# A change to a kernel

A Trainium2 kernel in raw Bass. Each change is traced through the code before it is run; then its result is given, and at the end why.

## The inputs

From the reference program:

~~~python
kernel_name = 'mk_lm_tower_d1_tok_ids768_r4_295233'
~~~

The reference program's inputs, by name, type and shape:

~~~text
x: int32 [32, 256]
mask_BS_i1_0: int32 [32, 256]
L0_tok_emb_word: float32 [8000, 192]
L0_tok_emb_pos: float32 [1024, 192]
L0_tok_emb_ln_s: float32 [192]
L0_tok_emb_ln_b: float32 [192]
L0_tok_Wq: float32 [4, 192, 192]
L0_tok_bq: float32 [4, 192]
L0_tok_Wk: float32 [4, 192, 192]
L0_tok_bk: float32 [4, 192]
L0_tok_Wv: float32 [4, 192, 192]
L0_tok_bv: float32 [4, 192]
L0_tok_Wo: float32 [4, 192, 192]
L0_tok_bo: float32 [4, 192]
L0_tok_ln1_s: float32 [4, 192]
L0_tok_ln1_b: float32 [4, 192]
L0_tok_W1: float32 [4, 192, 768]
L0_tok_b1: float32 [4, 768]
L0_tok_W2: float32 [4, 768, 192]
L0_tok_b2: float32 [4, 192]
L0_tok_ln2_s: float32 [4, 192]
L0_tok_ln2_b: float32 [4, 192]
L0_attn_W_attn: float32 [192, 576]
L0_attn_b_attn: float32 [576]
L0_attn_W_proj: float32 [192, 192]
L0_attn_b_proj: float32 [192]
L0_ffn_gate_weight: float32 [16, 192]
L0_ffn_Wg: float32 [16, 768, 192]
L0_ffn_Wu: float32 [16, 768, 192]
L0_ffn_Wd: float32 [16, 192, 768]
L0_ffn_Ws_g: float32 [384, 192]
L0_ffn_Ws_u: float32 [384, 192]
L0_ffn_Ws_d: float32 [192, 384]
~~~

## The kernel

This version passes the check below. Parts that the changes do not touch are left out, as marked.

~~~python
import numpy as np
import concourse.bass as bass
from concourse import mybir
from collections import namedtuple
from contextlib import ExitStack
F32 = mybir.dt.float32
BF16 = mybir.dt.bfloat16
I32 = mybir.dt.int32
ALU = mybir.AluOpType
ACT = mybir.ActivationFunctionType
AX = mybir.AxisListType.X
P = 128
D = 192
DC = 96
NH = 12
DH = 16
S = 256
W = 64
T = S // P
FF = 768
FC = FF // P
FS = 384
FSC = FS // P
E = 16
# ... lines 25 to 34 stand in the diff
BAND_COLS = [(0, 0, 192), (192, 64, 192)]
CAUSAL_Q = [(0, 0, 128), (128, 0, 256)]
CAUSAL_K = [(0, 0, 256), (256, 128, 128)]
SCOLS = 384
# ... lines 39 to 43 left out
Plan = namedtuple("Plan", "input qk proj v h1 up res stats mean center norm")
TOK_PLAN = Plan(input=1, qk=3, proj=2, v=6, h1=8, up=9, res=1, stats=2, mean=2, center=3, norm=4)
CAUSAL_PLAN = Plan(input=0, qk=1, proj=2, v=12, h1=10, up=12, res=2, stats=3, mean=4, center=5, norm=6)
LAG = 2
def constants():
    def cols(ranges, fn):
        m = np.zeros((P, SCOLS), np.float32)
        for t, (c, f0, w) in enumerate(ranges):
# ... lines 52 to 56 left out
    masks = np.stack([
# ... lines 58 to 76 left out
    same = (r[:, None] // seg == r[None, :] // seg)
    before = same & (r[:, None] < r[None, :])
# ... lines 79 to 88 left out
def wait_apart(eng, sem, value, held, held_value):
    eng.lower_val(value)
    eng.wait_ge(held, held_value)
    eng.wait_ge(sem, value)
class Semaphores:
# ... lines 94 to 98 left out
    def lift(self, sems):
        for s in sems:
            self.nc.sync.sem_inc(s, 1)
        self.nc.all_engine_barrier()
# ... lines 103 to 106 left out
class Phase:
    def __init__(self, sems, counts, tag, lifted):
        self.n, self.lifted = counts, lifted
        self.sem = {k: [sems(f"{tag}_{k}{s}") for s in ST] for k in counts}
        sems.lift([x for k in lifted for x in self.sem[k]])
    def value(self, key, it, k=None):
        n = self.n[key]
        return it * n + ((n if k is None else k) + (key in self.lifted))
    def wait(self, eng, key, s, it, k=None):
        assert k != 0 or key in self.lifted, key
        eng.wait_ge(self.sem[key][s], self.value(key, it, k))
    def wait_apart(self, eng, key, s, it, k, held, held_value):
        wait_apart(eng, self.sem[key][s], self.value(key, it, k), held, held_value)
    def inc(self, ins, key, s):
        ins.then_inc(self.sem[key][s], 16 if key in ("h_in", "am_in", "h_st", "x_st", "y_st", "s_st") else 1)
def build(nc, a, out, B, L, V):
    ctx = ExitStack()
    with ctx:
        N = B * S
        NT = N // P
        PAIRS = B // NST
        NIT = L * PAIRS
        CAP = N // E * 2
        hbuf = nc.dram_tensor("hbuf", [(L + 1) * N + NST * S, D], F32, kind="Internal").ap()
# ... lines 131 to 133 left out
        ids_d = nc.dram_tensor("ids_d", [E, CAP], I32, kind="Internal").ap()
# ... lines 135 to 138 left out
def embed(nc, a, hbuf, am_d, B, V, HROWS):
    N = B * S
    NT = N // P
    G = 4
# ... lines 143 to 145 left out
    with ExitStack() as ctx:
        sb = lambda name, shape, dt: ctx.enter_context(nc.sbuf_tensor("emb_" + name, shape, dt))
        sem = Semaphores(nc)
# ... lines 149 to 156 left out
        mv = [sb(f"mv{u}", [P, G, 2], F32) for u in range(2)]
        ve = [sb(f"ve{u}", [P, G], F32) for u in range(2)]
        half = sb("half", [P, G], F32)
        rstd = [sb(f"rstd{u}", [P, G], F32) for u in range(2)]
# ... lines 161 to 171 left out
        def _(sp):
# ... lines 173 to 179 left out
            for g in range(STEPS):
                sp.wait_ge(z_ok, g + 1)
                rows = hbuf[g * G * P:(g + 1) * G * P, :]
                sp.dma_start(rows.rearrange("(t p) d -> p t d", p=P), z[g % 2][:]).then_inc(z_out[g % 2], 16)
                if g == 0:
                    rows = hbuf[HROWS:HROWS + G * P, :]
                    sp.dma_start(rows.rearrange("(t p) d -> p t d", p=P), z[0][:]).then_inc(z_out[0], 16)
# ... lines 187 to 190 left out
        def _(pool):
            nc.gpsimd.memset(half[:], -0.5).then_inc(const_ok, 1)
            pool.wait_ge(ids_ok, 1)
            for g in range(STEPS + PAST):
# ... lines 195 to 201 left out
                if g >= PAST:
                    u = (g - PAST) % 2
                    pool.wait_ge(var_ok, g - PAST + 1)
                    nc.gpsimd.tensor_tensor(rstd[u][:], ve[u][:], half[:], ALU.pow).then_inc(rstd_ok, 1)
        @block.vector
        def _(dve):
# ... lines 208 to 221 left out
            src = 0
            for sh in (1, 2, 4, 8, 16, 32, 64):
# ... lines 224 to 227 left out
                src = 1 - src
# ... lines 229 to 232 left out
            def moments(g):
# ... lines 234 to 243 left out
                nc.vector.tensor_scalar(ve[u][:], mv[u][:, :, 1], 1e-12, None, ALU.add).then_inc(var_ok, 1)
# ... lines 245 to 262 left out
def tower(nc, a, hbuf, am_d, xs, sd, out, B, L):
    N = B * S
    NT = N // P
    PAIRS = B // NST
    NIT = L * PAIRS
    with ExitStack() as ctx:
        sb = lambda name, shape, dt: ctx.enter_context(nc.sbuf_tensor(name, shape, dt))
        sbs = lambda name, shape, dt: [sb(f"{name}{s}", shape, dt) for s in ST]
        sem = Semaphores(nc)
        bank = [[ctx.enter_context(nc.psum_tensor(f"bank{s}{i}", [P, 512], F32)) for i in range(4)] for s in ST]
        wqkv = sb("wqkv", [DC, 2, 3 * D], F32)
        wo = sb("wo", [DC, 2, D], F32)
        w1 = sb("w1", [DC, 2, FF], F32)
# ... lines 276 to 278 left out
        b1 = sb("b1", [P, FC], F32)
        BO = 3 * D
        L1S, L1B, B2, L2S, L2B = (i * D for i in range(5))
        wide = lambda at: vec[:, at:at + D].unsqueeze(1).to_broadcast([P, T, D])
        eye = sb("eye", [P, P], F32)
# ... lines 284 to 290 stand in the diff
        kb = sb("kb", [P, NT + 2 * NST * T], F32)
        amc = sb("amc", [P, NT], F32)
        half = sb("half", [P, T], F32)
        hcur = sbs("hcur", [P, T, D], F32)
        hT = sbs("hT", [DC, 2, S], F32)
        qk = sbs("qk", [P, T, 2, NH, DH], F32)
        rem = sbs("rem", [P, T, 2, NH, DH], F32)
        vaug = sbs("vaug", [P, T, NH, 32], F32)
        stack = sbs("stack", [P, T, 2, NH, STK], BF16)
        qT = sbs("qT", [P, NH, S], BF16)
        kT = sbs("kT", [P, NH, S], BF16)
        mx = sbs("mx", [P, T, NH], F32)
        mrow = sbs("mrow", [P, T, NH, 32], BF16)
        NPT = 4
        pT = sbs("pT", [P, NPT, SCOLS], F32)
# ... lines 306 to 310 left out
        h1 = sbs("h1", [P, T, D], F32)
        hout = sbs("hout", [P, T, D], F32)
        stt = sbs("stt", [P, T, 6], F32)
        mv = sbs("mv", [P, T, 2], F32)
        ve = sbs("ve", [P, T], F32)
        rstd = sbs("rstd", [P, T], F32)
        gw = sb("gw", [DC, 2, E], F32)
        xr = sbs("xr", [P, T, XROW], F32)
        sig = sbs("sig", [P, T, E], F32)
        sT = sbs("sT", [E, S], F32)
        w_front, w_back = sem("w_front"), sem("w_back")
        c_in, c_ok, kb_ok, half_ok = sem("c_in"), sem("c_ok"), sem("kb_ok"), sem("half_ok")
        common = dict(
            h_in=16, hT_ps=1, hT=1, qk_ps=2, v_ps=1, qk=2, v=1, stk=1, fill=6, ev_v=3, ev_s=3,
            sc1=NH, mx=NH, m=1, mT_ps=3, mT=3, sc2=NH, p=NH, pv=NH, ot=1, otT_ps=2, att=1,
# ... lines 326 to 356 left out
        def pe_fill(ph, pe, F, f, bank3_key):
# ... lines 358 to 366 left out
            dst = bank[s][f % 4][:].bitcast(BF16)
            side, h0 = f // 3, (f % 3) * 4
            for j in range(4):
                for t in range(T):
# ... lines 371 to 377 stand in the diff
                ph.wait(pe, "ev_s", s, F.it)
# ... lines 379 to 387 stand in the diff
            ph.wait(pe, "m", s, F.it)
            for f in range(3):
                dst = bank[s][f][:].bitcast(BF16)
                for j in range(4):
                    for t in range(T):
                        last = nc.tensor.transpose(dst[DC:P, j * S + t * P:j * S + (t + 1) * P],
                                                   mrow[s][:, t, f * 4 + j, :], eyeb[:], tile_position=(0, DC))
                ph.inc(last, "mT_ps", s)
        def pe_scores2(ph, pe, K, h, masks, kcols):
# ... lines 397 to 401 left out
            dst = bank[s][h % 2]
            nc.tensor.matmul(dst[:, 0:SCOLS], eyeb[:], maskb[:, masks + 1, :], start=True, stop=False)
# ... lines 404 to 407 left out
        def pe_product(ph, pe, K, h, kcols):
# ... lines 409 to 413 left out
            dst = bank[s][2 + g // 2]
# ... lines 415 to 454 left out
        def pe_h1_T(ph, pe, K, src):
            ph.wait(pe, "h1", K.s, K.it)
# ... lines 457 to 477 left out
        def pe_shared_up(ph, pe, K, f):
            s = K.s
            if f == 0:
                ph.wait(pe, "h1T", s, K.it)
                for t in range(T):
                    for c in range(2):
                        last = nc.tensor.matmul(bank[s][3][:, 480 + t * E:480 + (t + 1) * E],
                                                hT[s][:, c, t * P:(t + 1) * P], gw[:, c, :],
# ... lines 486 to 491 left out
                                            hT[s][:, c, :], start=(c == 0), stop=(c == 1))
            ph.inc(last, "sh_ps", s)
        def pe_shared_down(ph, pe, K):
            s = K.s
# ... lines 496 to 502 stand in the diff
                for f in range(FSC):
                    last = nc.tensor.matmul(bank[s][3][:, t * D:(t + 1) * D],
                                            flat_pT(s)[:, (FSC + f) * S + t * P:(FSC + f) * S + (t + 1) * P],
                                            w2[:, f, :], start=(f == 0), stop=(f == FSC - 1))
            ph.inc(last, "dn_ps", s)
        def tensor_half(ph, pe, F, K):
            causal = ph is not tok
            qcols, kcols, masks = (CAUSAL_Q, CAUSAL_K, 2) if causal else (BAND_COLS, BAND_COLS, 0)
            plan, up = (CAUSAL_PLAN, pe_shared_up) if causal else (TOK_PLAN, pe_up)
            for h in range(NH + LAG):
                if K and h < NH:
                    pe_scores2(ph, pe, K, h, masks, kcols)
# ... lines 515 to 530 left out
            for h in range(NH):
# ... lines 532 to 535 left out
                if F and h == plan.v:
                    pe_v(ph, pe, F)
                if K and h == plan.h1:
                    pe_h1_T(ph, pe, K, xr if causal else h1)
# ... lines 540 to 546 stand in the diff
                for f in range(NH - plan.up, FSC if causal else FC):
                    up(ph, pe, K, f)
            if F:
                pe_maxima(ph, pe, F)
            if K:
                (pe_shared_down if causal else pe_down)(ph, pe, K)
        def scalar_half(ph, act, F, K):
            causal = ph is not tok
            plan = CAUSAL_PLAN if causal else TOK_PLAN
            for h in range(NH):
# ... lines 557 to 571 left out
            if F:
                for f in (1, 3, 5):
                    dst = (qT if f < 3 else kT)[F.s][:, (f % 3) * 4:(f % 3) * 4 + 4, :]
# ... lines 575 to 601 left out
        class Chain:
# ... lines 603 to 609 left out
            def inc(self, ins):
                self.k += 1
                ins.then_inc(self.ph.sem[self.key][self.s], 1)
            def wait(self):
                self.dve.wait_ge(self.ph.sem[self.key][self.s], self.base + self.k)
            def wait_apart(self, held, held_value):
                wait_apart(self.dve, self.ph.sem[self.key][self.s], self.base + self.k, held, held_value)
            def end(self):
                assert self.k == self.ph.n[self.key], (self.key, self.k)
# ... lines 619 to 621 left out
        def norm_mean(ch):
            s = ch.s
            ch.wait_apart(c_ok, 9)
            nc.vector.bn_aggr(mv[s][:, 0, :], stt[s][:, 0, :])
            ch.inc(nc.vector.bn_aggr(mv[s][:, 1, :], stt[s][:, 1, :]))
        def norm_var(ch, key, eps):
# ... lines 628 to 639 stand in the diff
            for t in range(T):
                last = nc.vector.scalar_tensor_tensor(x[:, t, :], x[:, t, :], mv[s][:, t, 0:1], vec[:, scale:scale + D],
                                                      ALU.subtract, ALU.mult)
            ch.inc(last)
        def norm_finish(ch, it, x, key, shift, done):
            s = ch.s
            ch.ph.wait(ch.dve, key, s, it)
            ch.wait()
            for t in range(T):
                last = nc.vector.scalar_tensor_tensor(x[:, t, :], x[:, t, :], rstd[s][:, t:t + 1], vec[:, shift:shift + D],
                                                      ALU.mult, ALU.add)
            ch.ph.inc(last, done, s)
        def dve_qk(ph, dve, F):
            s = F.s
            if F.wf is not None:
# ... lines 655 to 679 left out
        def dve_stack(ph, dve, ch, F, kbcol):
# ... lines 681 to 686 left out
            ch.link(lambda: nc.vector.tensor_tensor(flat(rem[s]), flat(qk[s]), sl(0), ALU.subtract))
            ch.link(lambda: nc.vector.tensor_copy(sl(1), flat(rem[s])))
            ch.wait()
            nc.vector.tensor_tensor(side(0)[:, :, :, 5], rem[s][:, :, 0], side(0)[:, :, :, 1], ALU.subtract)
            nc.vector.tensor_tensor(side(1)[:, :, :, 4], rem[s][:, :, 1], side(1)[:, :, :, 1], ALU.subtract)
            for w, dst, src in ((0, 2, 0), (0, 4, 0), (0, 3, 1), (1, 3, 0), (1, 5, 0), (1, 2, 1)):
                nc.vector.tensor_copy(side(w)[:, :, :, dst], side(w)[:, :, :, src])
            ph.inc(nc.vector.tensor_copy(stack[s][:, :, 1, :, DC], kbcol.unsqueeze(2).to_broadcast([P, T, NH])),
                   "stk", s)
        def dve_fill(ph, dve, F, f):
            s = F.s
            dst = (qT if f < 3 else kT)[s][:, (f % 3) * 4:(f % 3) * 4 + 4, :]
            ph.wait(dve, "fill", s, F.it, f + 1)
# ... lines 700 to 711 stand in the diff
            ph.wait(dve, "mx", s, F.it)
            ch.inc(nc.vector.tensor_scalar(mx[s][:], mx[s][:], M_FLOOR, None, ALU.max))
            ch.link(lambda: nc.vector.tensor_copy(mrow[s][:, :, :, 1], mx[s][:]))
            ch.wait()
            ph.inc(nc.vector.tensor_tensor(mrow[s][:, :, :, 2], mx[s][:], mrow[s][:, :, :, 1], ALU.subtract), "m", s)
            ch.end()
        def dve_maxima_rows(ph, dve, F):
            for f in range(3):
                ph.wait(dve, "mT_ps", F.s, F.it, f + 1)
                ph.inc(nc.vector.tensor_copy(qT[F.s][DC:P, f * 4:f * 4 + 4, :], bank[F.s][f][DC:P, :].bitcast(BF16)),
                       "mT", F.s)
        def o_tokens(s, t):
            return bank[s][1 + t][:, 0:SCOLS].rearrange("p (h d) -> p h d", d=32)
# ... lines 725 to 746 left out
        def dve_add_unkept(ph, dve, ch, K):
            s = K.s
            ch.wait()
            ph.wait(dve, "u_ps", s, K.it)
# ... lines 751 to 760 left out
        def vector_half(ph, dve, F, K):
            causal = ph is not tok
            qcols = CAUSAL_Q if causal else BAND_COLS
# ... lines 764 to 778 left out
            if K:
                bc = Chain(ph, dve, K, "bl")
# ... lines 781 to 789 left out
            for h in range(NH):
                if F:
                    dve_row_max(ph, dve, F, h, qcols)
                if K:
                    s = K.s
                    normed = xr[s][:, :, 0:D] if causal else h1[s]
                    summed = hout[s] if causal else h1[s]
                    if h == plan.res:
                        ph.wait(dve, "wo_ps", s, K.it)
                        ph.wait(dve, "hb", s, K.it, 1)
                        bc.inc(nc.vector.tensor_tensor(flat_tok(summed), bank[s][1][:, 0:2 * D], flat_tok(resid[s]), ALU.add))
                    if h == plan.stats:
                        if causal:
                            ph.wait(dve, "x_st", s, K.it, 0)
                        bc.wait()
                        norm_stats(bc, summed)
                    if h == plan.mean:
                        norm_mean(bc)
                        norm_var(bc, "var1", 1e-5 if causal else 1e-12)
                    if h == plan.center and not causal:
                        dve.wait_ge(w_back, K.wb)
# ... lines 811 to 817 stand in the diff
                dve_maxima(ph, dve, fc, F)
                dve_v(ph, dve, F)
            if F and not causal:
                dve_maxima_rows(ph, dve, F)
            if K and causal:
                s = K.s
                next_front = K._replace(it=K.it + 1)
                input_norm_begin(ph, dve, next_front)
# ... lines 826 to 832 stand in the diff
                                                   flat_pT(s)[:, f * S:(f + 1) * S], bank[s][f][:, S:2 * S], ALU.mult),
                           "sh", s)
                    if f == 0:
                        input_norm_end(ph, dve, next_front)
            if F and causal:
                dve_maxima_rows(ph, dve, F)
            if K and causal:
                s = K.s
                ph.wait(dve, "dn_ps", s, K.it)
                ph.inc(nc.vector.tensor_tensor(flat_tok(att[s]), bank[s][3][:, 0:2 * D], flat_tok(hout[s]), ALU.add), "y", s)
# ... lines 843 to 859 left out
        def pool_half(ph, pool, F, K):
# ... lines 861 to 874 left out
            if K:
                s = K.s
                ph.wait(pool, "var1", s, K.it)
                ph.inc(nc.gpsimd.tensor_tensor(rstd[s][:], ve[s][:], half[:], ALU.pow), "rstd1", s)
                if not causal:
                    pool.wait_ge(w_back, K.wb)
                    ph.wait(pool, "h1", s, K.it)
# ... lines 882 to 905 left out
        def setup_dve(dve):
            dve.wait_ge(c_in, 16 * 6)
            nc.vector.tensor_copy(eyeb[:], eye[:]).then_inc(c_ok, 1)
            nc.vector.tensor_copy(maskb[:], maskf[:]).then_inc(c_ok, 1)
            nc.vector.memset(kb[:, NT:], 0.0).then_inc(c_ok, 1)
            nc.vector.tensor_scalar(kb[:, 0:NT], kb_i[:], 0, -NEG_KEY, ALU.is_gt, ALU.mult).then_inc(kb_ok, 1)
            dve.wait_ge(kb_ok, 1)
            nc.vector.tensor_scalar(kb[:, 0:NT], kb[:, 0:NT], NEG_KEY, None, ALU.add).then_inc(c_ok, 1)
            for s in ST:
                nc.vector.memset(vaug[s][:], 0.0)
                nc.vector.memset(mrow[s][:], 0.0)
                nc.vector.memset(stack[s][:, :, :, :, DC:], 0.0).then_inc(kb_ok, 1)
            dve.wait_ge(kb_ok, 3)
            for s in ST:
# ... lines 920 to 922 left out
                nc.vector.memset(stack[s][:, :, 1, :, DC + 1:DC + 3], -1.0).then_inc(c_ok, 1)
            nc.vector.memset(ve[0][:], 1.0).then_inc(c_ok, 1)
            nc.vector.memset(ve[1][:], 1.0).then_inc(c_ok, 1)
            nc.vector.memset(rstd[0][:], 1.0).then_inc(c_ok, 1)
            dve.wait_ge(c_ok, 9)
        with nc.Block() as block:
            @block.sync
            def _(sp):
                sp.dma_start(eye[:], a["c_eye"]).then_inc(c_in, 16)
                sp.dma_start(maskf[:], a["c_masks"].rearrange("m p c -> p m c")).then_inc(c_in, 16)
# ... lines 933 to 936 left out
                def load_h(it_in, s):
                    rows = hbuf[bass.ds(it_in * (NST * S) + s * S, S), :]
# ... lines 939 to 949 left out
                def store(K):
                    s = K.s
                    tok.wait_apart(sp, "h2", s, K.it, None, c_in, 96)
                    rows = hbuf[bass.ds((K.it + PAIRS) * (NST * S) + s * S, S), :]
                    tok.inc(sp.dma_start(rows.rearrange("(t p) d -> p t d", p=P), hout[s][:]), "h_st", s)
                def load_front(l):
                    sp.dma_start(wqkv[:], a["wqkv"][bass.ds(l, 1)].rearrange("o p c n -> (o p) c n")).then_inc(w_front, 16)
                    sp.dma_start(vecf[:], a["vec"][bass.ds(l, 1), 0:4 * D].to_broadcast([P, 4 * D])).then_inc(w_front, 16)
                def load_back(l):
                    for dst, key in ((wo, "wo"), (w1, "w1"), (w2, "w2")):
                        sp.dma_start(dst[:], a[key][bass.ds(l, 1)].rearrange("o p c n -> (o p) c n")).then_inc(w_back, 16)
                    sp.dma_start(vec[:], a["vec"][bass.ds(l, 1), 4 * D:9 * D].to_broadcast([P, 5 * D])).then_inc(w_back, 16)
                    sp.dma_start(b1[:], a["b1"][bass.ds(l, 1)].rearrange("o p n -> (o p) n")).then_inc(w_back, 16)
# ... lines 963 to 991 left out
            def _(pool):
                nc.gpsimd.memset(half[:], -0.5).then_inc(half_ok, 1)
                pool.wait_ge(half_ok, 1)
                pool.wait_ge(c_ok, 9)
                token_layers(pool, pool_half)
            @block.scalar
            def _(act):
                token_layers(act, scalar_half)
            @block.vector
            def _(dve):
# ... lines 1002 to 1004 left out
            def _(pe):
                pe.wait_ge(c_ok, 9)
# ... lines 1007 to 1013 left out
        with nc.Block() as block:
            @block.sync
            def _(sp):
                sp.dma_start(gw[:], a["gw"]).then_inc(c_in, 16)
                def load_h(i, s):
                    rows = hbuf[bass.ds(i * (NST * S) + (L * N + s * S), S), :]
                    car.inc(sp.dma_start(hcur[s][:], rows.rearrange("(t p) d -> p t d", p=P)), "h_in", s)
                def sync_half(ph, sp, F, K):
# ... lines 1022 to 1026 left out
                    if K:
                        s = K.s
                        rows = bass.ds(K.it * (NST * S) + s * S, S)
                        ph.wait(sp, "sig", s, K.it)
# ... lines 1031 to 1038 left out
                for s in ST:
                    for key, n in (("h_in", PAIRS + 1), ("x_st", PAIRS), ("s_st", PAIRS), ("y_st", PAIRS)):
                        sp.wait_ge(car.sem[key][s], 16 * n + (key in car.lifted))
            @block.gpsimd
            def _(pool):
# ... lines 1044 to 1047 left out
            def _(act):
# ... lines 1049 to 1051 left out
            def _(dve):
# ... lines 1053 to 1058 left out
            def _(pe):
                pe.wait_ge(c_in, 16 * 7)
                causal_layer(pe, tensor_half, car)
def choose(nc, a, sd, ids_d, N, CAP):
    SEG = P // E
# ... lines 1064 to 1067 left out
    with ExitStack() as ctx:
        sb = lambda name, shape, dt: ctx.enter_context(nc.sbuf_tensor("sel_" + name, shape, dt))
        sem = Semaphores(nc)
        sc = sb("sc", [P, LEN], F32)
        same = sb("same", [P, P], F32)
        before = sb("before", [P, P], F32)
# ... lines 1074 to 1079 left out
        eye = sb("eye_c", [P, P], F32)
# ... lines 1081 to 1110 left out
        sem.lift([thr_ok] + idp_ok + idi_ok + ids_st)
        block = ctx.enter_context(nc.Block())
        @block.sync
        def _(sp):
            sp.dma_start(sc[:], sd.rearrange("e (s n) -> (e s) n", n=LEN)).then_inc(tab_in, 16)
            for dst, key in ((same, "c_same"), (before, "c_before"), (bits, "c_bits"), (iota, "c_iota"),
                             (partc, "c_part"), (tilec, "c_tile"), (eye, "c_eye")):
                sp.dma_start(dst[:], a[key]).then_inc(tab_in, 16)
            with sp.Fori(0, E // 2) as i:
                for u in range(2):
                    sp.wait_ge(idi_ok[u], i + 2)
                    dst = ids_d[bass.ds(i * 2 + u, 1), :].rearrange("o (h l) -> (o h) l", l=32)
                    sp.dma_start(dst, ids_i[u][:]).then_inc(ids_st[u], 16)
            for u in range(2):
                sp.wait_ge(ids_st[u], 16 * (E // 2) + 1)
        @block.vector
        def _(dve):
# ... lines 1128 to 1133 left out
            with dve.Fori(0, 30) as k:
# ... lines 1135 to 1141 left out
                nc.vector.tensor_scalar(flag[:], ps_cnt[:, 0:1], float(CAP), None, ALU.is_ge).then_inc(flag_ok, 1)
                dve.wait_ge(flag_ok, k + 1)
                nc.vector.scalar_tensor_tensor(out=thr[:], in0=cand[:], scalar=flag[:], in1=thr[:],
                                               op0=ALU.mult, op1=ALU.max).then_inc(thr_ok, 1)
# ... lines 1146 to 1153 left out
            nc.vector.tensor_tensor_scan(scan[:], ones[:], eq[:], 0.0, ALU.mult, ALU.add).then_inc(blk_in, 1)
# ... lines 1155 to 1180 left out
            def tables(i):
                for u in range(2):
                    dve.wait_ge(idp_ok[u], i + 1)
                    rows = bass.ds((i * 2 + u) * SEG, SEG)
# ... lines 1185 to 1193 left out
                nc.vector.tensor_tensor(oh_lo[1][:, :, 1, :], oh_lo[1][:, :, 0, :],
                                        tileb[:].unsqueeze(2).to_broadcast([P, NTILE, 32]), ALU.mult).then_inc(oc[1], 1)
                for u in range(2):
# ... lines 1197 to 1200 left out
                    nc.vector.tensor_scalar(oh_lo[u][:, :, 0, :], oh_lo[u][:, :, 0, :], partc[:], None,
                                            ALU.mult).then_inc(oh_ok[u], 1)
            def read_ids(i):
# ... lines 1204 to 1206 left out
                for u in range(2):
                    dve.wait_ge(if_ok[u], i + 1)
                    dve.wait_ge(ids_st[u], i * 16 + 1)
                    nc.vector.scalar_tensor_tensor(out=ids_i[u][:], in0=ps_id[u][0:32, 32:64], scalar=float(P),
                                                   in1=ids_f[u][:], op0=ALU.mult, op1=ALU.add).then_inc(idi_ok[u], 1)
# ... lines 1212 to 1217 left out
        def _(pool):
            with pool.Fori(0, E // 2) as i:
                pool.wait_ge(oc[0], i + 1)
                nc.gpsimd.tensor_tensor(oh_lo[0][:, :, 1, :], oh_lo[0][:, :, 0, :],
                                        tileb[:].unsqueeze(2).to_broadcast([P, NTILE, 32]), ALU.mult).then_inc(by_tile, 1)
        @block.tensor
        def _(pe):
# ... lines 1225 to 1257 left out
def experts(nc, a, xs, ids_d, out, N, CAP):
    G = CAP // P
    HALF = 512
    NHALF = CAP // HALF
    y_out = out.rearrange("b s d -> (b s) d")
    U = (0, 1)
    with ExitStack() as ctx:
# ... lines 1265 to 1276 stand in the diff
        ps_x = [ctx.enter_context(nc.psum_tensor(f"ps_x{i}", [P, 512], F32)) for i in range(2)]
        ps_g = [ctx.enter_context(nc.psum_tensor(f"ps_g{i}", [P, 512], F32)) for i in range(2)]
        ps_u = [ctx.enter_context(nc.psum_tensor(f"ps_u{i}", [P, 512], F32)) for i in range(2)]
        ps_y = [ctx.enter_context(nc.psum_tensor(f"ps_y{i}", [P, 512], F32)) for i in range(2)]
        eye_in = sem("x_eye")
# ... lines 1282 to 1294 stand in the diff
            sp.dma_start(eye[:], a["c_eye"]).then_inc(eye_in, 16)
            def load(e, u):
                one = bass.ds(e, 1)
                sp.dma_start(idx[u][:], ids_d[one, :].rearrange("o (p g) -> (o p) g", g=G)).then_inc(i_in[u], 16)
                for dst, key in ((wg, "ewg"), (wu, "ewu"), (wd, "ewd")):
                    sp.dma_start(dst[u][:], a[key][one].rearrange("o p c n -> (o p) c n")).then_inc(w_in[u], 16)
            for u in U:
                load(u, u)
            with sp.Fori(0, E // 2 - 1) as i:
                for u in U:
                    sp.wait_ge(y_st, (i * 2 + u + 1) * (16 * G))
                    load(i * 2 + u + 2, u)
            sp.wait_ge(y_st, 16 * G * E)
        @block.gpsimd
        def _(pool):
# ... lines 1310 to 1315 left out
            def scatter(i, u):
                if not (isinstance(i, int) and i * 2 + u == 0):
                    pool.wait_ge(y_st, (i * 2 + u) * (16 * G))
                for g in range(G):
                    if g % 2 == 0:
                        wait_apart(pool, y_ok, (i * 2 + u) * NX + (g // 2 + 2), eye_in, 16)
                    pool.indirect_dma_start(y_out, bass.IndirectOffsetOnAxis(ap=idx[u][:, g:g + 1], axis=0),
                                            yb[u][:, g, :], None, compute_op=ALU.add).then_inc(y_st, 16)
# ... lines 1324 to 1326 left out
            for u in U:
                scatter(0, u)
                gather(1, u)
            with pool.Fori(1, E // 2 - 1) as i:
                for u in U:
                    scatter(i, u)
                    gather(i + 1, u)
            for u in U:
                scatter(E // 2 - 1, u)
        @block.scalar
        def _(act):
# ... lines 1338 to 1348 stand in the diff
            with act.Fori(0, E // 2 - 1) as i:
                for u in U:
                    gates(i * 2 + u)
                    read_xT(i * 2 + (u + 1))
            gates(E - 2)
            read_xT(E - 1)
            gates(E - 1)
        @block.vector
        def _(dve):
            def read_xT(e):
# ... lines 1359 to 1368 stand in the diff
                for k in range(NX):
                    dve.wait_ge(y_ps, e * NX + k + 1)
# ... lines 1371 to 1377 stand in the diff
                for u in U:
                    hidden(i * 2 + u)
                    read_xT(i * 2 + (u + 1))
                    weigh(i * 2 + u, u)
            hidden(E - 2)
            read_xT(E - 1)
            weigh(E - 2, 0)
            hidden(E - 1)
            weigh(E - 1, 1)
        @block.tensor
        def _(pe):
            def transposes(i, u):
                e = i * 2 + u
                pe.wait_ge(g_in[u], i * (16 * G) + 16 * G)
# ... lines 1392 to 1415 stand in the diff
                for k in range(NX):
                    pe.wait_ge(y_ok, e * NX + max(k, 1))
                    for j in range(2):
                        g = 2 * k + j
                        n0, o = g * P // HALF, g * P % HALF
                        for f in range(FC):
                            last = nc.tensor.matmul(ps_y[k % 2][:, j * D:(j + 1) * D], hid[:, n0, f, o:o + P],
                                                    wd[u][:, f, :], start=(f == 0), stop=(f == FC - 1))
                    last.then_inc(y_ps, 1)
            pe.wait_ge(eye_in, 16)
            transposes(0, 0)
            with pe.Fori(0, E // 2 - 1) as i:
# ... lines 1428 to 1433 left out
            last_pair = E // 2 - 1
# ... lines 1435 to 1439 left out
def kernel(**inputs):
    import concourse.bacc as bacc
    from concourse.bass_utils import run_bass_kernel_spmd
    g = {k: np.asarray(v) for k, v in inputs.items()}
    tok = {k[len("L0_tok_"):]: v for k, v in g.items() if k.startswith("L0_tok_")}
    B = g["x"].shape[0]
    L = tok["Wq"].shape[0]
# ... lines 1447 to 1452 stand in the diff
    wo = np.concatenate([tok["Wo"], one(g["L0_attn_W_proj"])])
    w1 = np.concatenate([tok["W1"], one(np.concatenate([tr(g["L0_ffn_Ws_g"]), tr(g["L0_ffn_Ws_u"])], -1))])
    w2 = np.concatenate([tok["W2"], one(np.concatenate([tr(g["L0_ffn_Ws_d"]), z((FF - FS, D))]))])
    vec = np.concatenate([
        np.concatenate([tok[k] for k in ("bq", "bk", "bv", "bo", "ln1_s", "ln1_b", "b2", "ln2_s", "ln2_b")], -1),
        one(np.concatenate([g["L0_attn_b_attn"], g["L0_attn_b_proj"], z(5 * D)]))])
    b1 = np.concatenate([tok["b1"], z((1, FF))]).reshape(L + 1, FC, P)
    arrays = {
# ... lines 1461 to 1468 stand in the diff
    nc = bacc.Bacc("TRN2", target_bir_lowering=False, num_devices=1)
    feed, aps = {}, {}
    for name, v in arrays.items():
        v = np.ascontiguousarray(v)
# ... lines 1473 to 1478 left out
~~~

## The check

Each version is built for the chip and then run in the instruction-level simulator with its race detector on. The run must end, and the outputs must be finite and agree with the reference within bounds. A version can fail by a data race, a semaphore race, a deadlock, NaN or inf, wrong values, a read of memory that it has not written, or a refusal by the build. The simulator fills memory that was never written with NaN and refuses most reads of bytes that still belong to an earlier tile. The race detector takes semaphore waits and drains, with what follows from them, as order. Queue order serves between TensorE's matmuls and transposes, except in the row-tile case below; on another engine it does not order a compute instruction's write after an earlier compute instruction's read, whatever the distance. It also counts as data races, when nothing orders them, two engines on one PSUM bank and 32-partition quadrant, reads included; two matmuls from different row tiles of one tiling mode into one bank and quadrant; and two Pool instructions in which different Q7 cores both read or both write the same 16 partitions, the cores being counted from each operand's start partition. A wait on an engine's compute instruction covers its earlier compute instructions. Most reads of SBUF or PSUM bytes last written under another tensor's name are refused, padding included.

## Change 1, to the kernel above

~~~diff
--- before.py
+++ after.py
@@ -25,10 +25,11 @@
 NST = 2
 SLOTS = 6
 STK = P
-XROW = D + E
+D64 = 64
+SIG0 = D + D64
+XROW = SIG0 + E
 NEG_BAND = -1.0e30
 NEG_KEY = -1.0e30
-NEG_START = -3.0e38
 M_FLOOR = -4.0e9
 SCALE = 0.25
 ST = (0, 1)
@@ -284,7 +285,6 @@
         eyeb = sb("eyeb", [P, P], BF16)
         maskf = sb("maskf", [P, 4, SCOLS], F32)
         maskb = sb("maskb", [P, 4, SCOLS], BF16)
-        spare = sb("spare", [P, NH, SCOLS], BF16)
         window = sb("window", [P, T, S], F32)
         rope = sb("rope", [P, T, 3, DH], F32)
         kb_i = sb("kb_i", [P, NT], I32)
@@ -371,7 +371,7 @@
                     last = nc.tensor.transpose(dst[:, j * S + t * P:j * S + (t + 1) * P],
                                                stack[s][:, t, side, h0 + j, :], eyeb[:])
             ph.inc(last, "fill", s)
-        def pe_scores1(ph, pe, F, h, qcols):
+        def pe_scores1(ph, pe, F, h, masks, qcols):
             s = F.s
             if h == 0:
                 ph.wait(pe, "ev_v", s, F.it)
@@ -379,9 +379,10 @@
             if h >= 3:
                 ph.wait(pe, "mx", s, F.it, h - 2)
             dst = bank[s][h % 3]
+            nc.tensor.matmul(dst[:, 0:SCOLS], eyeb[:], maskb[:, masks, :], start=True, stop=False)
             for t, (c0, f0, w) in enumerate(qcols):
                 last = nc.tensor.matmul(dst[:, c0:c0 + w], qT[s][:, h, t * P:(t + 1) * P],
-                                        kT[s][:, h, f0:f0 + w], start=(t == 0), stop=(t == T - 1))
+                                        kT[s][:, h, f0:f0 + w], start=False, stop=(t == T - 1))
             ph.inc(last, "sc1", s)
         def pe_maxima(ph, pe, F):
             s = F.s
@@ -496,7 +497,7 @@
             ph.wait(pe, "sig", s, K.it)
             ph.wait(pe, "sh", s, K.it, 1)
             for t in range(T):
-                last = nc.tensor.transpose(bank[s][0][0:E, t * P:(t + 1) * P], xr[s][:, t, D:XROW], eye[:])
+                last = nc.tensor.transpose(bank[s][0][0:E, t * P:(t + 1) * P], xr[s][:, t, SIG0:XROW], eye[:])
             ph.inc(last, "sT_ps", s)
             ph.wait(pe, "sh", s, K.it)
             for t in range(T):
@@ -540,7 +541,7 @@
                 if K and h >= plan.up:
                     up(ph, pe, K, h - plan.up)
                 if F:
-                    pe_scores1(ph, pe, F, h, qcols)
+                    pe_scores1(ph, pe, F, h, masks, qcols)
             if F and plan.v == NH:
                 pe_v(ph, pe, F)
             if K:
@@ -628,12 +629,16 @@
             s = ch.s
             ch.wait()
             ch.ph.inc(nc.vector.tensor_scalar(ve[s][:], mv[s][:, :, 1], eps, None, ALU.add), key, s)
-        def norm_scale(ch, it, x, dst, key, done=None):
+        def norm_scale(ch, it, x, dst, key, done=None, twice=False):
             s = ch.s
             ch.ph.wait(ch.dve, key, s, it)
             for t in range(T):
                 last = nc.vector.tensor_scalar(dst[:, t, :], x[:, t, :], mv[s][:, t, 0:1],
                                                rstd[s][:, t:t + 1], ALU.subtract, ALU.mult)
+            if twice:
+                for t in range(T):
+                    last = nc.vector.tensor_scalar(xr[s][:, t, D:SIG0], x[:, t, P:D], mv[s][:, t, 0:1],
+                                                   rstd[s][:, t:t + 1], ALU.subtract, ALU.mult)
             ch.inc(last) if done is None else ch.ph.inc(last, done, s)
         def norm_center(ch, x, scale):
             s = ch.s
@@ -700,12 +705,14 @@
             ph.inc(nc.vector.tensor_copy(dst, bank[s][f % 4][:].bitcast(BF16)), "ev_v", s)
         def dve_row_max(ph, dve, F, h, qcols):
             s = F.s
-            ph.wait_apart(dve, "sc1", s, F.it, h + 1, c_ok, 9)
+            ph.wait(dve, "sc1", s, F.it, h + 1)
             src = bank[s][h % 3]
-            masks = 0 if qcols is BAND_COLS else 2
-            for t, (c0, _, w) in enumerate(qcols):
-                last = nc.vector.tensor_tensor_reduce(spare[:, h, c0:c0 + w], src[:, c0:c0 + w], maskf[:, masks, c0:c0 + w],
-                                                      1.0, NEG_START, ALU.add, ALU.max, mx[s][:, t, h:h + 1])
+            if qcols is BAND_COLS:
+                last = nc.vector.tensor_reduce(mx[s][:, :, h], src[:, 0:SCOLS].rearrange("p (t k) -> p t k", t=T),
+                                               AX, ALU.max)
+            else:
+                for t, (c0, _, w) in enumerate(qcols):
+                    last = nc.vector.tensor_reduce(mx[s][:, t, h:h + 1], src[:, c0:c0 + w], AX, ALU.max)
             ph.inc(last, "mx", s)
         def dve_maxima(ph, dve, ch, F):
             s = F.s
@@ -811,7 +818,7 @@
                         norm_center(bc, h1[s], L1S)
                     if h == plan.norm:
                         if causal:
-                            norm_scale(bc, K.it, summed, normed, "rstd1", "h1")
+                            norm_scale(bc, K.it, summed, normed, "rstd1", "h1", twice=True)
                         else:
                             norm_finish(bc, K.it, h1[s], "rstd1", L1B, "h1")
             if F:
@@ -826,7 +833,7 @@
                 ph.wait(dve, "ex", s, K.it)
                 bc.link(lambda: nc.vector.tensor_scalar(sig[s][:], sig[s][:], 1.0, None, ALU.add))
                 bc.wait()
-                ph.inc(nc.vector.reciprocal(xr[s][:, :, D:XROW], sig[s][:]), "sig", s)
+                ph.inc(nc.vector.reciprocal(xr[s][:, :, SIG0:XROW], sig[s][:]), "sig", s)
                 for f in range(FSC):
                     ph.wait(dve, "sg", s, K.it, f + 1)
                     ph.inc(nc.vector.tensor_tensor(flat_pT(s)[:, (FSC + f) * S:(FSC + f + 1) * S],
@@ -1265,12 +1272,12 @@
         sb = lambda name, shape, dt: ctx.enter_context(nc.sbuf_tensor("exp_" + name, shape, dt))
         sem = Semaphores(nc)
         eye = sb("eye_x", [P, P], F32)
-        wg = [sb(f"wg{u}", [DC, 2, FF], F32) for u in U]
-        wu = [sb(f"wu{u}", [DC, 2, FF], F32) for u in U]
+        wg = [sb(f"wg{u}", [P, 2, FF], F32) for u in U]
+        wu = [sb(f"wu{u}", [P, 2, FF], F32) for u in U]
         wd = [sb(f"wd{u}", [P, FC, D], F32) for u in U]
         idx = [sb(f"idx{u}", [P, G], I32) for u in U]
         xg = [sb(f"xg{u}", [P, G, XROW], F32) for u in U]
-        xT = sb("xT", [DC, 2, CAP], F32)
+        xT = sb("xT", [P, 2, CAP], F32)
         hid = sb("hid", [P, NHALF, FC, HALF], F32)
         sg = [sb(f"sg{u}", [P, HALF], F32) for u in U]
         yb = [sb(f"yb{u}", [P, G, D], F32) for u in U]
@@ -1282,13 +1289,13 @@
         w_in = [sem(f"x_w{u}") for u in U]
         i_in = [sem(f"x_i{u}") for u in U]
         g_in = [sem(f"x_g{u}") for u in U]
-        xT_ps, xT_v, xT_s, gu_ps, sg_ok, hid_ok, y_ps, y_ok = (sem("x_xTp"), sem("x_xTv"), sem("x_xTs"), sem("x_gup"),
+        xT_ps, xT_v, xT_s, g_ps, u_ps, top_ps, sg_ok, hid_ok, y_ps, y_ok = (sem("x_xTp"), sem("x_xTv"), sem("x_xTs"), sem("x_gp"), sem("x_up"), sem("x_top"),
                                                                 sem("x_sg"), sem("x_hid"), sem("x_yp"), sem("x_y"))
         y_st = sem("x_yst")
         NX = G // 2
         NF = NHALF * FC
         ctx.callback(sem.close)
-        sem.lift([y_ok, hid_ok])
+        sem.lift([y_ok, hid_ok, sg_ok])
         block = ctx.enter_context(nc.Block())
         @block.sync
         def _(sp):
@@ -1338,11 +1345,11 @@
             def read_xT(e):
                 for k in range(1, NX, 2):
                     act.wait_ge(xT_ps, e * NX + k + 1)
-                    nc.scalar.copy(xT[:, :, k * 2 * P:(k + 1) * 2 * P], ps_x[k % 2][0:DC, :].rearrange("p (c n) -> p c n", c=2)
+                    nc.scalar.copy(xT[:, :, k * 2 * P:(k + 1) * 2 * P], ps_x[k % 2][:].rearrange("p (c n) -> p c n", c=2)
                                    ).then_inc(xT_s, 1)
             def gates(e):
                 for k in range(NF):
-                    act.wait_ge(gu_ps, e * NF + k + 1)
+                    act.wait_ge(g_ps, e * NF + k + 1)
                     act.wait_ge(hid_ok, e * NF + max(k, 1))
                     nc.scalar.activation(sg[k % 2][:], ps_g[k % 2][:], ACT.Silu).then_inc(sg_ok, 1)
             read_xT(0)
@@ -1359,10 +1366,11 @@
                 for k in range(0, NX, 2):
                     dve.wait_ge(xT_ps, e * NX + k + 1)
                     nc.vector.tensor_copy(xT[:, :, k * 2 * P:(k + 1) * 2 * P],
-                                          ps_x[k % 2][0:DC, :].rearrange("p (c n) -> p c n", c=2)).then_inc(xT_v, 1)
+                                          ps_x[k % 2][:].rearrange("p (c n) -> p c n", c=2)).then_inc(xT_v, 1)
             def hidden(e):
                 for k in range(NF):
-                    dve.wait_ge(sg_ok, e * NF + k + 1)
+                    dve.wait_ge(sg_ok, e * NF + k + 2)
+                    dve.wait_ge(u_ps, e * NF + k + 1)
                     nc.vector.tensor_tensor(hid[:, k // FC, k % FC, :], sg[k % 2][:], ps_u[k % 2][:], ALU.mult
                                             ).then_inc(hid_ok, 1)
             def weigh(e, u):
@@ -1371,7 +1379,7 @@
                     for j in range(2):
                         g = 2 * k + j
                         last = nc.vector.tensor_scalar(yb[u][:, g, :], ps_y[k % 2][:, j * D:(j + 1) * D],
-                                                       xg[u][:, g, bass.ds(e + D, 1)], None, ALU.mult)
+                                                       xg[u][:, g, bass.ds(e + SIG0, 1)], None, ALU.mult)
                     last.then_inc(y_ok, 1)
             read_xT(0)
             with dve.Fori(0, E // 2 - 1) as i:
@@ -1392,24 +1400,44 @@
                 for k in range(NX):
                     if k >= 2:
                         pe.wait_ge(xT_s if k % 2 else xT_v, e * (NX // 2) + k // 2)
-                    for c in range(2):
-                        for j in range(2):
-                            last = nc.tensor.transpose(ps_x[k % 2][0:DC, c * 2 * P + j * P:c * 2 * P + (j + 1) * P],
-                                                       xg[u][:, 2 * k + j, c * DC:(c + 1) * DC], eye[:])
+                    for j in range(2):
+                        row = xg[u][:, 2 * k + j, :]
+                        nc.tensor.transpose(ps_x[k % 2][:, j * P:(j + 1) * P], row[:, 0:P], eye[:])
+                        last = nc.tensor.transpose(ps_x[k % 2][:, 2 * P + j * P:2 * P + (j + 1) * P],
+                                                   row[:, P:SIG0], eye[:])
                     last.then_inc(xT_ps, 1)
             def gate_up(i, u):
                 e = i * 2 + u
                 pe.wait_ge(xT_v, (e + 1) * (NX // 2))
                 pe.wait_ge(xT_s, (e + 1) * (NX // 2))
                 pe.wait_ge(w_in[u], i * 48 + 48)
-                for k in range(NF):
+                def piece(n, c, top, start, stop):
+                    k = n // 2
                     n0, f = (k // FC) * HALF, k % FC
-                    pe.wait_ge(hid_ok, e * NF + max(k, 1))
-                    for w, dst in ((wg, ps_g), (wu, ps_u)):
-                        for c in range(2):
-                            last = nc.tensor.matmul(dst[k % 2][:], w[u][:, c, f * P:(f + 1) * P],
-                                                    xT[:, c, n0:n0 + HALF], start=(c == 0), stop=(c == 1))
-                    last.then_inc(gu_ps, 1)
+                    if start:
+                        pe.wait_ge(hid_ok if n % 2 else sg_ok, e * NF + max(k, 1))
+                    if not top and c == 0:
+                        pe.wait_ge(top_ps, e * (2 * NF) + n + 1)
+                    w, dst = ((wu, ps_u) if n % 2 else (wg, ps_g))
+                    rows = slice(0, D64) if top else slice(D64, P)
+                    last = nc.tensor.matmul(dst[k % 2][:], w[u][rows, c, f * P:(f + 1) * P],
+                                            xT[rows, c, n0:n0 + HALF], start=start, stop=stop)
+                    if top and c == 1 - n % 2:
+                        last.then_inc(top_ps, 1)
+                    if stop:
+                        last.then_inc(u_ps if n % 2 else g_ps, 1)
+                for k in range(NF + 1):
+                    if k < NF:
+                        piece(2 * k, 0, True, True, False)
+                    if k > 0:
+                        piece(2 * k - 1, 0, False, False, False)
+                    if k < NF:
+                        piece(2 * k, 1, True, False, False)
+                    if k > 0:
+                        piece(2 * k - 1, 1, False, False, True)
+                    if k < NF:
+                        piece(2 * k + 1, 0, True, True, False)
+                        piece(2 * k, 0, False, False, True)
             def down(i, u):
                 e = i * 2 + u
                 pe.wait_ge(hid_ok, e * NF + (NF + 1))
@@ -1447,6 +1475,7 @@
     V = tok["emb_word"].shape[0]
     chunks = lambda w, p: np.swapaxes(w.reshape(w.shape[:-2] + (w.shape[-2] // p, p, w.shape[-1])), -3, -2)
     tr = lambda w: np.swapaxes(w, -1, -2)
+    last_twice = lambda w: np.stack([w[..., 0:P, :], np.concatenate([w[..., P:D, :], w[..., P:D, :]], -2)], -2)
     z = lambda n: np.zeros(n, np.float32)
     one = lambda w: w[None]
     wqkv = np.concatenate([np.concatenate([tok["Wq"], tok["Wk"], tok["Wv"]], -1), one(g["L0_attn_W_attn"])])
@@ -1461,8 +1490,8 @@
         "x": g["x"], "mask": g["mask_BS_i1_0"], "emb_word": tok["emb_word"], "emb_pos": tok["emb_pos"][:S],
         "emb_ln": one(np.concatenate([tok["emb_ln_s"], tok["emb_ln_b"]])),
         "wqkv": chunks(wqkv, DC), "wo": chunks(wo, DC), "w1": chunks(w1, DC), "w2": chunks(w2, P), "vec": vec,
-        "b1": tr(b1), "gw": chunks(tr(g["L0_ffn_gate_weight"]), DC), "ewg": chunks(tr(g["L0_ffn_Wg"]), DC),
-        "ewu": chunks(tr(g["L0_ffn_Wu"]), DC), "ewd": chunks(tr(g["L0_ffn_Wd"]), P),
+        "b1": tr(b1), "gw": chunks(tr(g["L0_ffn_gate_weight"]), DC), "ewg": last_twice(tr(g["L0_ffn_Wg"])),
+        "ewu": last_twice(tr(g["L0_ffn_Wu"])), "ewd": chunks(tr(g["L0_ffn_Wd"]), P),
     }
     arrays.update(constants())
     arrays.update(select_constants(B * S, P // E))
~~~

### Trace

1. The hunks, in order.
- Constants: `SIG0 = D + D64` = 256, `XROW` = 272 (was 208). `NEG_START` goes.
- `spare` goes from the tower's SBUF.
- `pe_scores1` gains a mask matmul into `bank[s][h % 3]`. The q·k matmuls become start=False, and the caller passes `masks`.
- `pe_shared_down` and the `reciprocal` move the gate columns to `SIG0:XROW`.
- `norm_scale(twice=True)` also writes `xr[s][:, t, D:SIG0]`.
- `dve_row_max` becomes `tensor_reduce`, with a plain wait on sc1.
- experts: `wg`, `wu`, `xT` have 128 partitions. `gu_ps` splits into `g_ps`, `u_ps`, `top_ps`, and `sg_ok` is lifted.
- `read_xT`, `gates`, `hidden`, `weigh`, `transposes`, `gate_up` follow. The host packs with `last_twice`.

2. Scores. Does the mask matmul cover the columns accumulated onto? It writes `dst[:, 0:SCOLS]`, 384 fp32 = 1536 bytes, in one bank, start=True. The band pieces are 0..191 and 192..383; the causal ones are 0..127 and 128..383. All lie inside, so both start=False matmuls add to mask values, and they come from the full row tile in queue order. Plane 0 or 2 is the one the old DVE line took from `maskf`. `pe_scores2` takes `masks + 1`, so the planes do not mix. `maskb` is copied in `setup_dve`, and the PE starts with `pe.wait_ge(c_ok, 9)`. The mask matmul stands after the bank waits (ev_v and ev_s, and `mx` at h-2 for h >= 3). At h=3 it reuses bank 0 only after the reduction of h=0.

3. Row maximum. Band: `src[:, 0:SCOLS]` viewed as [128, 2, 192], reduced over the innermost axis, gives [128, 2], and `mx[s][:, :, h]` is [128, 2]. Causal: width 128, then 256, each into [128, 1]. One fp32 PSUM input on VectorE is legal. Does the lost `c_ok` wait leave something open? DVE itself ended setup with `dve.wait_ge(c_ok, 9)`, so that wait was already met. The next rewrite of `mx` follows sc1; the PE issues that after `pe_maxima`, which waited "m", incremented by the last reader of `mx`. The write-after-read is therefore ordered. The reduction no longer reads masks or writes `spare`. The positional order of `tensor_reduce`'s axis and operation is not settled by a printed call.

4. `xr`. Columns 0:192 come from the normal scale, 192:256 from `x[:, t, P:D]` (64 wide into 64 wide), 256:272 from the reciprocal. All 272 are written before "sig", which the store waits for. The new writes could overtake an earlier store of the slot; DVE waited x_st with k=0 (value it*16 + 1, lifted) at `plan.stats` = 3, before `plan.norm` = 6, so they cannot. "h1" is on the last instruction, which covers the earlier ones. The statistics and `rstd` are the operands the first loop already waited for. The `xs` allocation and the gather are in lines left out; the forecast does not rest on them.

5. Host packing and contraction. `last_twice` on [E,192,768] stacks rows 0:128 and rows 128:192 twice, giving [E,128,2,768], which matches `wg[u]`. Transposing `row[:, P:SIG0]` yields 128 partitions: features 128..191 in 0:64 and again in 64:128. The copy [128,2,256] fills `xT[:, :, k*256:(k+1)*256]`.
Gate (n even): top c0 = features 0..63, top c1 = 128..191, bottom c0 = 64..127. Up (n odd): top c0 = 0..63, bottom c0 = 64..127, bottom c1 = 128..191 from the duplicate. Each sums all 192 once, with one start and one stop.

6. Row tiles. Top pieces sit in rows 0:64, bottom ones in 64:128, and both write one bank. The Trainium skill's PSUM page says different row tiles may not access one bank together and that software must order them. Is each crossing ordered?
PE order at k=0: top(0,c0), top(0,c1) with top_ps=1, top(1,c0) with top_ps=2, bottom(0,c0) after top_ps>=1, g_ps=1. At k=1: top(2,c0), bottom(1,c0) after top_ps>=2, top(2,c1) with top_ps=3, bottom(1,c1) with u_ps=1, top(3,c0) with top_ps=4, bottom(2,c0) after top_ps>=3.
The increment condition `c == 1 - n % 2` picks c1 for gates and c0 for ups, each the last top piece of its group. A middle n = 2k gives count n+1. At k=NF, bottom(2NF-1,c0) waits 2NF, already issued, and the next e starts from e*2NF. Increments come in n order. Neighbours between waits that share a bank, such as top(2k,c0) and top(2k,c1), or bottom(2k-1,c0) and bottom(2k-1,c1), are one row tile. Others use `ps_g` against `ps_u`.

7. Bank reuse, bottom back to top. Gate k starts after sg_ok >= e*NF+max(k,1). With the lift, k=2 at e=0 needs 2, so activation 0 has run, and it waited g_ps>=1, the bottom stop of `ps_g[0]`. At k=0 of e=1 the value NF+1 means all NF activations. Ups use hid_ok likewise: k=2 needs 2, so multiply 0, which waited u_ps>=1. Both crossings close, including ACT or DVE reads against PE writes. k=NF-1 needs index NF-3, its bank's previous user.

8. Consumers. `hidden` waits sg_ok e*NF+k+2, which with the lift means k+1 activations, then u_ps k+1. `gates` waits g_ps k+1 and hid_ok max(k,1), so `sg[k % 2]` was read by multiply k-2. Is there a cycle? Gate k needs activation k-2, whose g_ps came in trip k-2. Up k needs multiply k-2, whose bottom pieces come in trip k-1, before this start. Activation k-2 needs multiply k-4, earlier still. No circular wait appears, the last trip included.

9. `xT` reuse. ACT leaves `gates(e)` having seen only g_ps, while up's last bottom pieces may still read `xT`. Its `read_xT(e+1)` waits xT_ps from the next transposes; the skill's TensorE page has matmuls completing in program order, so that covers `gate_up(e)` if issued before them. The call order stands in lines left out. DVE leaves `hidden(e)` having seen u_ps, which covers those reads.

10. Operands and space. Bases 0 and 64 with 64 rows are legal row tiles, and output starts at partition 0. `wg`, `wu`, `xT` keep their bytes per partition. `xg` grows by 512*G bytes over both buffers. The tower frees 9216 bytes and adds 1024. `bass.ds(e + SIG0, 1)` reaches at most 271.

11. The riskiest new access is the bottom c=0 matmul into a bank that the other row tile has just written. `pe.wait_ge(top_ps, e * (2 * NF) + n + 1)` closes it, and the sg_ok and hid_ok waits close the reverse crossing. What remains is the unseen call order around `xT` and the argument order of `tensor_reduce`. The forecast is a pass.

Verdict before the run: it passes the check (chance of passing: 82 in 100).

### Result

The version passed the check. It also gave the right result on a Trainium2 chip.

## Why change 1 passed

A near version failed with a data race:

~~~text
PsumBankConflict: PSUM bank conflict (core 0): PE WRITE(ps_g0) and the earlier PE WRITE(ps_g0) both use PSUM bank 2, partitions 0-31, and nothing orders them: the earlier instruction is PE instruction #38779 and engine PE is only synchronized with PE instructions through #38777. PSUM collision: two Tensor Engine matmuls from different row tiles (stationary operands at SBUF partitions 0 and 64, tiling mode 64x128) write the same PSUM bank quadrant (partitions 0-127 and 0-127) without ordering. The PE array runs different row tiles of one tiling mode concurrently; on trn2 this is NRT error 1004 (PSUM_COLLISION) at 4 or more fp32 columns per matmul and silently wrong sums at 1-2 columns.
[cut]
~~~

From that version to this one (the hunks that bear on the fault; 3 others are left out):

~~~diff
--- before.py
+++ after.py
@@ -1290,5 +1290,5 @@
         i_in = [sem(f"x_i{u}") for u in U]
         g_in = [sem(f"x_g{u}") for u in U]
-        xT_ps, xT_v, xT_s, gu_ps, sg_ok, hid_ok, y_ps, y_ok = (sem("x_xTp"), sem("x_xTv"), sem("x_xTs"), sem("x_gup"),
+        xT_ps, xT_v, xT_s, g_ps, u_ps, top_ps, sg_ok, hid_ok, y_ps, y_ok = (sem("x_xTp"), sem("x_xTv"), sem("x_xTs"), sem("x_gp"), sem("x_up"), sem("x_top"),
                                                                 sem("x_sg"), sem("x_hid"), sem("x_yp"), sem("x_y"))
         y_st = sem("x_yst")
@@ -1296,5 +1296,5 @@
         NF = NHALF * FC
         ctx.callback(sem.close)
-        sem.lift([y_ok, hid_ok])
+        sem.lift([y_ok, hid_ok, sg_ok])
         block = ctx.enter_context(nc.Block())
         @block.sync
@@ -1414,11 +1415,17 @@
                     k = n // 2
                     n0, f = (k // FC) * HALF, k % FC
-                    if start and n % 2 == 0:
-                        pe.wait_ge(hid_ok, e * NF + max(k, 1))
+                    if start:
+                        pe.wait_ge(hid_ok if n % 2 else sg_ok, e * NF + max(k, 1))
+                    if not top and c == 0:
+                        pe.wait_ge(top_ps, e * (2 * NF) + n + 1)
                     w, dst = ((wu, ps_u) if n % 2 else (wg, ps_g))
                     rows = slice(0, D64) if top else slice(D64, P)
-                    return nc.tensor.matmul(dst[k % 2][:], w[u][rows, c, f * P:(f + 1) * P],
+                    last = nc.tensor.matmul(dst[k % 2][:], w[u][rows, c, f * P:(f + 1) * P],
                                             xT[rows, c, n0:n0 + HALF], start=start, stop=stop)
-                for k in range(0, NF + 1):
+                    if top and c == 1 - n % 2:
+                        last.then_inc(top_ps, 1)
+                    if stop:
+                        last.then_inc(u_ps if n % 2 else g_ps, 1)
+                for k in range(NF + 1):
                     if k < NF:
                         piece(2 * k, 0, True, True, False)
~~~

The place most likely to break is a bank shared by two row tiles. Stationary rows `slice(0, D64)` and `slice(D64, P)` both accumulate into `dst[k % 2]`. The message and the Trainium skill's PSUM page give the same rule: different row tiles of one tiling mode may not write one bank and quadrant unordered. TensorE queue order is not enough here.

Two waits supply the order. From top to bottom, `pe.wait_ge(top_ps, e * (2 * NF) + n + 1)` holds the first bottom matmul until the last top one of group n has completed. That last one is c=1 for a gate and c=0 for an up, as `if top and c == 1 - n % 2` selects. From bottom back to top, `pe.wait_ge(hid_ok if n % 2 else sg_ok, e * NF + max(k, 1))` passes only after the bank's earlier reader, which itself waited for that bank's last bottom matmul.

The near version had no `top_ps` and waited only under `if start and n % 2 == 0`. Its message names two PE writes to `ps_g0`, from stationary partitions 0 and 64. The earlier write is PE instruction #38779, and engine PE was synchronized with its own instructions only through #38777, so nothing ordered the later write after it. Likely these are the last top and the following bottom matmul of one gate group, because the message does not number the later write or say which matmul of the group each one is.

The trace in hindsight. Step 6 decided it, with step 7 for the reverse crossing; both counts hold when redone.

Step 9 has one false phrase: ACT leaves `gates(e)` "having seen only g_ps". Each trip also has `act.wait_ge(hid_ok, e * NF + max(k, 1))`; in the last trip, with the lift, that covers multiplies through index NF-3. The last up group is still not covered, so the concern and its closing by the next `xT_ps` stand.

The result settles two open doubts in the simulator: the `tensor_reduce` argument order in step 3, and the call order around `xT` in step 9, which rested on left-out lines. It also settles the `xs` allocation and the gather left open in step 4. The chip run gave the right result as well.

To carry over. When a contraction is split over row tiles of one tiling mode that accumulate into one PSUM bank and quadrant, check for a completion wait or an explicit drain at every crossing between tiles, both inside a group and when the bank is reused, since TensorE queue order does not serve there.
